# First residual layer norm moved from VectorE onto ScalarE and spread over the divide-and-conquer levels, with an earlier clear of the eigenvector buffer

A Trainium2 kernel in raw Bass, reviewed for correctness before it was run.

## The reference

~~~python
import numpy as np
import jax
import jax.numpy as jnp
def _softmax(x, axis=-1):
    return jax.nn.softmax(x, axis=axis)
def _gelu(x):
    return jax.nn.gelu(x, approximate=True)
def _silu(x):
    return jax.nn.silu(x)
def _sigmoid(x):
    return jax.nn.sigmoid(x)
def _layernorm(x, axis=-1, eps=1e-05):
    m = jnp.mean(x, axis=axis, keepdims=True)
    v = jnp.var(x, axis=axis, keepdims=True)
    return (x - m) / jnp.sqrt(v + eps)
def _scatter_add(tgt, idx, src, axis=0):
    return tgt.at[idx].add(src)
def _segment_sum(src, seg, n):
    return jax.ops.segment_sum(src, seg, n)
kernel_name = 'mk_adj_resnorm_d2_adj_r2_800468'
def setup_inputs(seed: int=0):
    np.random.seed(seed)
    _w = jnp.asarray
    def _rec_inputs():
        import jax
        import jax.numpy as jnp
        _gk = jax.random.key(seed)
        x = -0.000125 + 0.9999 * jax.random.normal(jax.random.fold_in(_gk, 1), (16, 512, 128), jnp.float32)
        _a = jax.random.bernoulli(jax.random.fold_in(_gk, 2), 0.03125, (512, 512))
        _a = jnp.logical_or(_a, jnp.swapaxes(_a, -1, -2))
        _a = jnp.logical_or(_a, jnp.eye(512, dtype=bool))
        _af = _a.astype(jnp.float32)
        _af = _af * jax.random.uniform(jax.random.fold_in(_gk, 3), (512, 512), jnp.float32, 0.05, 0.000488281)
        adj = _af
        return (x, adj)
    x, adj = _rec_inputs()
    def _L0_gnn_setup():
        import jax, jax.numpy as jnp
        import numpy as np
        B, T, D, H = (64, 1024, 128, 128)
        MAX_SKIP = 4
        def _lstm_last(Wih, Whh, bih, bhh, xs):
            N, _, Hd = xs.shape
            bias = bih + bhh
            def step(carry, x_t):
                h, c = carry
                g = x_t @ Wih.T + h @ Whh.T + bias
                i, f, gg, o = jnp.split(g, 4, axis=-1)
                c = jax.nn.sigmoid(f) * c + jax.nn.sigmoid(i) * jnp.tanh(gg)
                h = jax.nn.sigmoid(o) * jnp.tanh(c)
                return ((h, c), None)
            init = (jnp.zeros((N, Hd), xs.dtype), jnp.zeros((N, Hd), xs.dtype))
            (h_last, _), _ = jax.lax.scan(step, init, jnp.swapaxes(xs, 0, 1))
            return h_last
        key = jax.random.key(seed)
        ks = jax.random.split(key, 8)
        s = 0.05
        x = jax.random.normal(ks[0], (B, T, D), jnp.float32)
        adj = jax.random.uniform(ks[1], (T, T), jnp.float32) / T
        Wg0 = jax.random.normal(ks[2], (D, H), jnp.float32) * s
        bg0 = jnp.zeros((H,), jnp.float32)
        Wg1 = jax.random.normal(ks[3], (H, H), jnp.float32) * s
        bg1 = jnp.zeros((H,), jnp.float32)
        Wih = jax.random.normal(ks[4], (MAX_SKIP, 4 * H, H), jnp.float32) * s
        Whh = jax.random.normal(ks[5], (MAX_SKIP, 4 * H, H), jnp.float32) * s
        bih = jax.random.normal(ks[6], (MAX_SKIP, 4 * H), jnp.float32) * s
        bhh = jax.random.normal(ks[7], (MAX_SKIP, 4 * H), jnp.float32) * s
        return dict(x=x, adj=adj, Wg0=Wg0, bg0=bg0, Wg1=Wg1, bg1=bg1, Wih=Wih, Whh=Whh, bih=bih, bhh=bhh)
    _L0_gnn_all = _L0_gnn_setup()
    _L0_gnn_in = {k: v for k, v in _L0_gnn_all.items() if k in ('Wg0', 'bg0', 'Wg1', 'bg1', 'Wih', 'Whh', 'bih', 'bhh')}
    del _L0_gnn_all
    def _L1_gnn_setup():
        import jax, jax.numpy as jnp
        import numpy as np
        B, N, D_IN, HID, D_OUT = (64, 512, 128, 128, 128)
        key = jax.random.key(seed)
        kf, ka, kw1, kw2 = jax.random.split(key, 4)
        features = jax.random.normal(kf, (B, N, D_IN), dtype=jnp.float32)
        A = jax.random.uniform(ka, (N, N), dtype=jnp.float32)
        A = 0.5 * (A + A.T)
        lim1 = float(np.sqrt(6.0 / (D_IN + HID)))
        lim2 = float(np.sqrt(6.0 / (HID + D_OUT)))
        W1 = jax.random.uniform(kw1, (D_IN, HID), minval=-lim1, maxval=lim1, dtype=jnp.float32)
        b1 = jnp.zeros((HID,), jnp.float32)
        W2 = jax.random.uniform(kw2, (HID, D_OUT), minval=-lim2, maxval=lim2, dtype=jnp.float32)
        b2 = jnp.zeros((D_OUT,), jnp.float32)
        return {'features': features, 'A': A, 'W1': W1, 'b1': b1, 'W2': W2, 'b2': b2}
    _L1_gnn_all = _L1_gnn_setup()
    _L1_gnn_in = {k: v for k, v in _L1_gnn_all.items() if k in ('W1', 'b1', 'W2', 'b2')}
    del _L1_gnn_all
    return {'x': x, 'adj': adj, 'L0_gnn_Wg0': _L0_gnn_in['Wg0'], 'L0_gnn_bg0': _L0_gnn_in['bg0'], 'L0_gnn_Wg1': _L0_gnn_in['Wg1'], 'L0_gnn_bg1': _L0_gnn_in['bg1'], 'L0_gnn_Wih': _L0_gnn_in['Wih'], 'L0_gnn_Whh': _L0_gnn_in['Whh'], 'L0_gnn_bih': _L0_gnn_in['bih'], 'L0_gnn_bhh': _L0_gnn_in['bhh'], 'L1_gnn_W1': _L1_gnn_in['W1'], 'L1_gnn_b1': _L1_gnn_in['b1'], 'L1_gnn_W2': _L1_gnn_in['W2'], 'L1_gnn_b2': _L1_gnn_in['b2']}
def reference(x, adj, L0_gnn_Wg0, L0_gnn_bg0, L0_gnn_Wg1, L0_gnn_bg1, L0_gnn_Wih, L0_gnn_Whh, L0_gnn_bih, L0_gnn_bhh, L1_gnn_W1, L1_gnn_b1, L1_gnn_W2, L1_gnn_b2):
    import jax
    import jax.numpy as jnp
    def _L0_gnn_ref(x, adj, Wg0, bg0, Wg1, bg1, Wih, Whh, bih, bhh):
        import jax, jax.numpy as jnp
        import numpy as np
        B, T, D, H = (64, 1024, 128, 128)
        MAX_SKIP = 4
        def _lstm_last(Wih, Whh, bih, bhh, xs):
            N, _, Hd = xs.shape
            bias = bih + bhh
            def step(carry, x_t):
                h, c = carry
                g = x_t @ Wih.T + h @ Whh.T + bias
                i, f, gg, o = jnp.split(g, 4, axis=-1)
                c = jax.nn.sigmoid(f) * c + jax.nn.sigmoid(i) * jnp.tanh(gg)
                h = jax.nn.sigmoid(o) * jnp.tanh(c)
                return ((h, c), None)
            init = (jnp.zeros((N, Hd), xs.dtype), jnp.zeros((N, Hd), xs.dtype))
            (h_last, _), _ = jax.lax.scan(step, init, jnp.swapaxes(xs, 0, 1))
            return h_last
        h = jax.nn.relu(jnp.einsum('ts,bsh->bth', adj, x @ Wg0 + bg0))
        h = jax.nn.relu(jnp.einsum('ts,bsh->bth', adj, h @ Wg1 + bg1))
        Bv, Tv, Hd = h.shape
        for p in range(1, MAX_SKIP + 1):
            nw = Tv // p
            wins = h[:, :nw * p, :].reshape(Bv * nw, p, Hd)
            last = _lstm_last(Wih[p - 1], Whh[p - 1], bih[p - 1], bhh[p - 1], wins)
            idx = jnp.arange(nw) * p + (p - 1)
            h = h.at[:, idx, :].set(last.reshape(Bv, nw, Hd))
        return h
    def _L1_gnn_ref(features, A, W1, b1, W2, b2):
        import jax, jax.numpy as jnp
        import numpy as np
        B, N, D_IN, HID, D_OUT = (64, 512, 128, 128, 128)
        deg = jnp.sum(A, axis=0) + jnp.sum(A, axis=1) - jnp.diagonal(A)
        d_inv_sqrt = jnp.where(deg > 0, jax.lax.rsqrt(deg), 0.0)
        L = jnp.diag(deg) - A
        L_norm = d_inv_sqrt[:, None] * L * d_inv_sqrt[None, :]
        _, U = jnp.linalg.eigh(L_norm)
        agg = jnp.einsum('mn,bnd->bmd', U.T, features)
        h = jax.nn.relu(agg @ W1 + b1)
        out = h @ W2 + b2
        return jnp.einsum('nm,bmd->bnd', U, out)
    x = _layernorm(x + _L0_gnn_ref(x, adj, L0_gnn_Wg0, L0_gnn_bg0, L0_gnn_Wg1, L0_gnn_bg1, L0_gnn_Wih, L0_gnn_Whh, L0_gnn_bih, L0_gnn_bhh), axis=-1)
    x = _layernorm(x + _L1_gnn_ref(x, adj, L1_gnn_W1, L1_gnn_b1, L1_gnn_W2, L1_gnn_b2), axis=-1)
    return x
_drawn_inputs = setup_inputs
def setup_inputs(seed=0):
    import zlib
    import numpy as np
    out = dict(_drawn_inputs(seed))
    spreads = {'L0_gnn_bg0': (0.0, 0.8),
     'L0_gnn_bg1': (0.0, 0.8),
     'L1_gnn_b1': (0.0, 0.1),
     'L1_gnn_b2': (0.0, 0.1)}
    factors = {'L0_gnn_Wg0': 8.0,
     'L0_gnn_Wg1': 7.457,
     'L0_gnn_Wih': 4.328,
     'L0_gnn_Whh': 8.0,
     'L0_gnn_bih': 2.829,
     'L0_gnn_bhh': 2.899}
    for name, (base, spread) in spreads.items():
        noise = np.random.default_rng([zlib.crc32(name.encode()), seed]).standard_normal(out[name].shape)
        drawn = base * np.exp(spread * noise) if base else spread * noise
        out[name] = jnp.asarray(drawn.astype(out[name].dtype))
    for name, factor in factors.items():
        out[name] = (out[name] * factor).astype(out[name].dtype)
    return out
~~~

## The kernel before

This version passed the check below.

Parts that the change does not touch are left out, as marked.

~~~python
from contextlib import ExitStack
import concourse.bass as bass
from concourse import mybir
ALU = mybir.AluOpType
ACT = mybir.ActivationFunctionType
F32 = mybir.dt.float32
U32 = mybir.dt.uint32
I32 = mybir.dt.int32
AX = mybir.AxisListType
P = 128
N = 512
NT = N // P
LS = 16
B = 16
D = 128
GROUPS = B // NT
LB = N // LS
SWEEPS = 36
STEPS = N - 2
DEFLATION_ROUNDS = 3
ROOT_STEPS = 10
LEVELS = [32, 64, 128, 256, 512]
NB = 16
# ... lines 24 to 47 left out
PRODS, ASKS = job_counts()
def lstm_steps():
    return [(p, i, t) for p in range(1, 5) for i in range(lstm_shape(p)[3]) for t in range(p)]
STEPS_L = lstm_steps()
STEP_AT = {key: n for n, key in enumerate(STEPS_L)}
# ... lines 53 to 57 left out
PE_SHARE = {"ax": 4.0, "h1": 2.0, "z": 2.0, "h2": 5.0}
GNN_WINDOWS = 12
# ... lines 60 to 79 left out
WINDOWS = windows()
# ... lines 81 to 92 left out
REFLECTORS = reflector_steps()
# ... lines 94 to 98 left out
R_BASE = {lv: sum(len(REFLECTORS[i]) for i in range(lv)) for lv in range(len(LEVELS) + 1)}
def program(nc, x, adj, wg0, bg0, wg1, bg1, wih, whh, bih, bhh, w1, b1, w2, b2, out):
    with ExitStack() as ctx:
        def sb(name, shape, dt=F32):
            return ctx.enter_context(nc.sbuf_tensor(name, shape, dt))
        def sem(name):
            return ctx.enter_context(nc.semaphore(name))
        bank = [ctx.enter_context(nc.psum_tensor(f"bank{i}", [P, N], F32)) for i in range(8)]
# ... lines 107 to 139 left out
        warm = sb("warm", [LB, 2]); taus = sb("taus", [P, 2, NT])
        vt, vt2, mix, pole_gap = hid[:, 0:4, :], hid[:, 4:8, :], hid[:, 8:12, :], hid[:, 12:16, :]
        acols, gate_row = mix, vrow
        flatpair = pair[:].rearrange("p k s -> p (k s)")
        mrows = (flatpair[:, 0:N], flatpair[:, N:2 * N], vyrow[:], scrow[:])
        leaf_out = pair[0:LB, 0:P, :].rearrange("l (i a) b -> l i (a b)", i=LS)
        near, far, run, sines = [q[0:LB, k * LS * LS:(k + 1) * LS * LS] for q, k in ((vyrow, 0), (vyrow, 1), (scrow, 0), (scrow, 1))]
        xs = sb("xs", [P, B, NT, D]); ga = sb("ga", [P, NT, N]); gb = sb("gb", [P, NT, N])
        wg = sb("wg", [P, 4, D]); bias_rows = sb("bias_rows", [P, 3, N]); bcol = sb("bcol", [P, 2, 4, 4]); b1col = sb("b1col", [P, 1])
        stat = sb("stat", [P, 4, B * NT]); mean = sb("mean", [P, 2 * NT]); sums_ = sb("sums_", [P, 4 * NT]); pausep = sb("pausep", [P, 4])
        dif = sb("dif", [P, NT, N])
        ltm = sb("ltm", [P, NT, N]); onehot = sb("onehot", [P, NT, N])
        cols = sb("cols", [P, 40, NT]); rows = sb("rows", [P, 12, N + 8]); diag = sb("diag", [P, NT, P])
        blk = sb("blk", [P, 3, P]); fill = sb("fill", [P, 2, P]); pay = sb("pay", [P, NT, 3]); eb = sb("eb", [P, P])
        win128, win256 = degrow[:, 0:224], disrow[:, 0:192]
        lt64, lt32, e64 = degrow[:, 224:288], degrow[:, 288:320], disrow[:, 192:256]
        base_col = (c4[:, 28:29], c4[:, 29:30])
        gidx = sb("gidx", [P, NT]); g100 = sb("g100", [P, NT])
        leaf_rows = sem("leaf_rows"); leaf_in = sem("leaf_in"); root_in = sem("root_in"); root_out = sem("root_out")
        rot_ready = sem("rot_ready"); pool_link = sem("pool_link")
        leaves_done = sem("leaves_done"); vt_clear = sem("vt_clear"); vt_in = sem("vt_in"); dval_out = sem("dval_out")
        dc_ops = sem("dc_ops"); dc_prods = sem("dc_prods"); dc_sqrt = sem("dc_sqrt"); dc_root = sem("dc_root"); dc_scale = sem("dc_scale")
        vt_copied = sem("vt_copied"); mask_ops = sem("mask_ops"); mask_prods = sem("mask_prods")
        refl_ps = sem("refl_ps"); refl_sb = sem("refl_sb"); refl_low = sem("refl_low")
        dval = nc.dram_tensor("dval", (N,), F32, kind="Internal").ap()
        s_w = sem("s_w"); s_x = sem("s_x"); wt_ps = sem("wt_ps"); wt_sb = sem("wt_sb")
        adj_ps = sem("adj_ps"); adj_sb = sem("adj_sb"); lstm_link = sem("lstm_link"); lz_clear = sem("lz_clear"); sums_ps = sem("sums_ps"); sums_sb = sem("sums_sb"); ax_ps = sem("ax_ps"); ax_sb = sem("ax_sb")
        h1_ps = sem("h1_ps"); h1_sb = sem("h1_sb"); z_ps = sem("z_ps"); z_sb = sem("z_sb"); h2_ps = sem("h2_ps"); h2_sb = sem("h2_sb")
        gates_ps = sem("gates_ps"); gates_sb = sem("gates_sb"); cell_ready = sem("cell_ready"); tanh_ready = sem("tanh_ready"); state_ready = sem("state_ready")
        back_ps = sem("back_ps"); back_used = sem("back_used"); var_ready = sem("var_ready"); var_root = sem("var_root"); x1_done = sem("x1_done")
        q_ps = sem("q_ps"); q_sb = sem("q_sb"); m_h = sem("m_h"); m_hs = sem("m_hs")
        m_o = sem("m_o"); m_os = sem("m_os"); m_y = sem("m_y"); m_ys = sem("m_ys"); un_ps = sem("un_ps"); un_sb = sem("un_sb"); b_done = sem("b_done")
        room = rows[:].rearrange("p a b -> p (a b)")
        adj_t, spot = gb, room[:, 8 * N:12 * N].rearrange("p (q n) -> p q n", q=4)
        raw, gact, ax, h1, adj_sums = (dif, ga), (dif, spot), dif, lap, vrow
        cell, state, part, part2 = ga[:, 0:2, :], ga[:, 2:4, :], lap[:, 0:2, :], lap[:, 2:4, :]
        wih_t = room[:, 4 * N:8 * N].rearrange("p (q n) -> p q n", q=4)
        whh_t = room[:, 0:4 * N].rearrange("p (q n) -> p q n", q=4)
        s_in = sem("s_in"); s_const = sem("s_const"); s_pool = sem("s_pool")
        dve_link = sem("dve_link")
        pre_ops = sem("pre_ops"); pre_prods = sem("pre_prods"); sqrt_in = sem("sqrt_in"); sqrt_out = sem("sqrt_out")
        a_ready = sem("a_ready"); norm_in = sem("norm_in"); tail_link = sem("tail_link"); tail_in = sem("tail_in"); tail_ps = sem("tail_ps"); v2_ready = sem("v2_ready"); edge_ready = sem("edge_ready"); p_ready = sem("p_ready"); w0_ready = sem("w0_ready"); norm_ps = sem("norm_ps"); norm_root = sem("norm_root"); rowz_ps = sem("rowz_ps")
        y_done = sem("y_done"); x_ready = sem("x_ready"); vy_ps = sem("vy_ps"); vy_saved = sem("vy_saved"); x2_ready = sem("x2_ready"); vp_ps = sem("vp_ps")
        w_ready = sem("w_ready"); w2_ready = sem("w2_ready"); panx_ps = sem("panx_ps"); panx_sb = sem("panx_sb"); update_ps = sem("update_ps"); updated = sem("updated")
        tri_link = sem("tri_link"); turns_done = sem("turns_done"); diag_in = sem("diag_in"); diag_ps = sem("diag_ps"); s_out = sem("s_out")
        block = ctx.enter_context(nc.Block())
        @block.sync
        def _(sp):
# ... lines 188 to 190 left out
            sp.dma_start(dif[:].rearrange("p q (g k) -> p q g k", k=D), wih.rearrange("q (g p) k -> p q g k", p=P)).then_inc(s_w, 16)
            sp.dma_start(ga[:].rearrange("p q (g k) -> p q g k", k=D), whh.rearrange("q (g p) k -> p q g k", p=P)).then_inc(s_w, 16)
            for i, r in enumerate((bg0, bg1, b2)):
                for t in range(NT):
                    sp.dma_start(bias_rows[:, i, t * D:(t + 1) * D], r.partition_broadcast(P)).then_inc(s_w, 16)
            with nc.allow_non_contiguous_dma("bias vectors to columns"):
                sp.dma_start(b1col[:], b1.rearrange("(p o) -> p o", o=1)).then_inc(s_w, 16)
                sp.dma_start(bcol[:, 0, :, :], bih.rearrange("q (g p) -> p q g", p=P)).then_inc(s_w, 16)
                sp.dma_start(bcol[:, 1, :, :], bhh.rearrange("q (g p) -> p q g", p=P)).then_inc(s_w, 16)
            sp.dma_start(xs[:], x.rearrange("b (t p) d -> p b t d", p=P)).then_inc(s_x, 16)
            sp.wait_ge(leaf_rows, 1)
            sp.dma_start(ld[:], junk[0:1, :]).then_inc(leaf_in, 16)
# ... lines 203 to 212 left out
            for g in range(GROUPS):
                for t in range(NT):
                    sp.wait_ge(b_done, NT * g + t + 1)
                    sp.dma_start(out[4 * g:4 * g + 4, t * P:(t + 1) * P, :].rearrange("b p d -> p b d"), xs[:, 4 * g:4 * g + 4, t, :]).then_inc(s_out, 16)
            sp.wait_ge(s_out, 16 * NT * GROUPS)
        @block.gpsimd
        def _(pool):
            pool.memset(ident[:], 0.0).then_inc(s_pool, 1)
            pool.memset(ones[:], 1.0).then_inc(s_const, 1)
            pool.iota(iotai[:], pattern=[[1, N]], base=0, channel_multiplier=0).then_inc(s_const, 1)
            pool.iota(pidxi[:], pattern=[[1, 1]], base=0, channel_multiplier=1).then_inc(s_const, 1)
            pool.wait_ge(s_pool, 1)
            pool.affine_select(out=ident[:], in_=ident[:], compare_op=ALU.not_equal, fill=1.0, base=0,
                               pattern=[[-1, P]], channel_multiplier=1).then_inc(s_const, 1)
            n = [0]
            def link(ins):
                n[0] += 1
                ins.then_inc(pool_link, 1)
                pool.wait_ge(pool_link, n[0])
            pool.memset(lz[:], 0.0)
            pool.memset(zero[:], 0.0)
            link(pool.memset(lzr[:], 0.0))
            pool.memset(lzr[:].rearrange("l r j -> l (r j)")[:, 0:LS * LS:LS + 1], 1.0)
            link(pool.memset(lz[:].rearrange("l r j -> l (r j)")[:, LS - 1:LS * LS - 1:LS - 1], 1.0))
            pool.memset(spare[:, 0:1], 0.0).then_inc(lz_clear, 1)
            linked = 0
            for k in range(STEPS):
                t0 = (k + 1) // P
                pool.wait_ge(a_ready, k + 1)
                if k:
                    pool.wait_ge(tail_ps, k)
                pool.tensor_tensor(sq[:, 0, t0:], acols[:, t0:, k], ltm[:, t0:, k + 1], ALU.mult).then_inc(tail_link, 1)
                linked += 1
                pool.wait_ge(tail_link, linked)
                if t0 == NT - 1:
                    pool.tensor_tensor(xn[:, 2:3], sq[:, 0, t0:], sq[:, 0, t0:], ALU.mult).then_inc(tail_in, 1)
                else:
                    pool.tensor_tensor(sq[:, 1, t0:], sq[:, 0, t0:], sq[:, 0, t0:], ALU.mult).then_inc(tail_link, 1)
                    linked += 1
                    for t in range(t0 + 1, NT - 1):
                        pool.wait_ge(tail_link, linked)
                        pool.tensor_tensor(sq[:, 1, t:t + 1], sq[:, 1, t:t + 1], sq[:, 1, t - 1:t], ALU.add).then_inc(tail_link, 1)
                        linked += 1
                    pool.wait_ge(tail_link, linked)
                    pool.tensor_tensor(xn[:, 2:3], sq[:, 1, NT - 1:], sq[:, 1, NT - 2:NT - 1], ALU.add).then_inc(tail_in, 1)
            pool.wait_ge(turns_done, 1)
            pool.tensor_copy(leaf_out, lz[:, :, ::-1].rearrange("l r j -> l j r")).then_inc(leaves_done, 1)
            pool.wait_ge(back_ps, B)
            pool.memset(vt, 0.0).then_inc(vt_clear, 1)
            for p in range(NT):
                pool.wait_ge(refl_sb, R_BASE[1] + p + 1)
                pool.tensor_tensor(lap[:, p, P:2 * P], lap[:, p, 0:P], ltm[:, 0, 0:P], ALU.mult).then_inc(refl_low, 1)
        @block.scalar
        def _(act):
            for t in range(NT):
                act.wait_ge(adj_ps, t + 1)
                act.activation(adj_t[:, t, :], bank[4 + t][:], ACT.Copy).then_inc(adj_sb, 1)
            act.wait_ge(sqrt_in, 1)
            act.activation(sc[:, 0:1], degrow[:, 0:1], ACT.Sqrt)
            act.activation(disrow[:], degrow[:], ACT.Sqrt).then_inc(sqrt_out, 1)
            for i in range(2):
                for q in range(4):
                    act.wait_ge(wt_ps, 4 * i + q + 1)
                    act.activation((wih_t[:, q, :], whh_t[:, q, :])[i], bank[(2, 3, 5, 6)[q]][:], ACT.Copy).then_inc(wt_sb, 1)
            for k in range(STEPS):
                t0, j = (k + 1) // P, k % NB
                T = NT - t0
                act.wait_ge(norm_ps, k + 1)
                act.activation(ts[:, 0:1], bank[0][:, 0:1], ACT.Sqrt).then_inc(norm_root, 1)
                if k:
                    act.wait_ge(w_ready, k)
# ... lines 284 to 291 left out
                act.activation(swap[:, t0:, j, 0], vcols[:, t0:, k], ACT.Copy)
                act.activation(pan[:, t0:, :, j, 1], vcols[:, t0:, k].unsqueeze(2).to_broadcast([P, T, 4]), ACT.Copy).then_inc(v2_ready, 1)
                act.wait_ge(p_ready, k + 1)
                act.activation(w0[:, t0:], pcol[:, t0:], ACT.Copy, scale=tau_row[:, k:k + 1]).then_inc(w0_ready, 1)
                act.wait_ge(a_ready, k + 2)
                act.activation(vyrow[:, k:k + 1], bank[3][:, 0:1], ACT.Copy).then_inc(vy_saved, 1)
# ... lines 298 to 314 left out
            def lstm(n):
                p, i, t = STEPS_L[n]
                cs = slice(0, lstm_shape(p)[2])
                for h in range(2):
# ... lines 319 to 321 left out
                    for q in range(4):
                        if q == 1 and t == 0:
                            continue
                        m = act.activation(gact[h][:, q, cs], bank[4 * h + q][:, cs], ACT.Tanh if q == 2 else ACT.Sigmoid, bias=bcol[:, 0, p - 1, q:q + 1])
                    m.then_inc(gates_sb, 1)
                for h in range(2):
# ... lines 328 to 335 left out
            act.wait_ge(sums_ps, 1)
            act.activation(adj_sums[0:1, :], bank[0][0:1, :], ACT.Copy).then_inc(sums_sb, 1)
            for w in range(SWEEPS):
                act.wait_ge(root_in, 3 * w + 1)
                act.activation(lq[:, 14:16], lq[:, 12:14], ACT.Sqrt).then_inc(root_out, 1)
                act.wait_ge(root_in, 3 * w + 2)
                act.activation(bh[:, 1:2], bh[:, 0:1], ACT.Sqrt).then_inc(root_out, 1)
                if w < len(WINDOWS):
                    window(w)
                if w < len(WINDOWS) and isinstance(WINDOWS[w][-1], int):
                    act.activation(warm[:, 1:2], warm[:, 0:1], ACT.Sqrt)
                act.wait_ge(root_in, 3 * w + 3)
                act.activation(qr[:], qs[:], ACT.Sqrt).then_inc(root_out, 1)
            for w in range(SWEEPS, len(WINDOWS)):
                window(w)
            act.wait_ge(var_ready, 1)
            act.activation(stat[:, 1, :], stat[:, 0, :], ACT.Sqrt).then_inc(var_root, 1)
            def reflectors(lv):
                for n, step in enumerate(REFLECTORS[lv]):
                    what, p = step[0], step[1]
                    act.wait_ge(refl_ps, R_BASE[lv] + n + 1)
                    b = bank[4 + p]
                    if what == "gram":
                        m = act.activation(lap[:, p, 0:P], b[:, 0:P], ACT.Copy, scale=taus[:, 1, p:p + 1])
                    if what == "start":
                        act.activation(lap[:, p, 0:P], b[:, 0:P], ACT.Copy)
                        m = act.activation(lap[:, p, 2 * P:3 * P], b[:, 2 * P:3 * P], ACT.Copy)
                    if what == "square":
                        m = act.activation(lap[:, p, 0:2 * P], b[:, 0:2 * P], ACT.Copy)
                    if what == "grow":
                        m = act.activation(lap[:, p, 2 * P:3 * P], b[:, 2 * P:3 * P], ACT.Copy)
                    if what == "across":
                        m = act.activation(mrows[p][:, p * P:], b[:, p * P:], ACT.Copy, scale=taus[:, 0, p:p + 1])
                    if what == "block":
                        m = act.activation(mrows[p][:, p * P:], b[:, p * P:], ACT.Copy, scale=-1.0)
                    if what == "front":
                        m = act.activation(junk[:, p * P:], bank[4][:, p * P:], ACT.Copy)
# ... lines 373 to 381 left out
            def copy_vt(lv, n, job, dst):
                act.wait_ge(dc_prods, PRODS[lv, job])
                W = max(n, P)
                for t in range(NT):
                    g = t * P // W * W
                    m = act.activation(dst[:, t, g:g + W], bank[4 + t][:, 0:W], ACT.Copy)
                m.then_inc(vt_copied, 1)
            for lv, n in enumerate(LEVELS):
                F = N if n == N else n if folded(n) else NT * n
                copy_vt(lv, n, "turn1", vt2)
                act.wait_ge(dc_sqrt, lv * 2 + 1)
                act.activation(rows[:, 11, 1:1 + F], rows[:, 7, 1:1 + F], ACT.Sqrt).then_inc(dc_root, 1)
                copy_vt(lv, n, "turn2", vt)
                copy_vt(lv, n, "turn3", vt2)
                reflectors(lv)
                act.wait_ge(dc_sqrt, lv * 2 + 2)
                act.activation(cols[:, 31, :], cols[:, 30, :], ACT.Sqrt).then_inc(dc_root, 1)
                act.wait_ge(dc_prods, PRODS[lv, "nrm"])
                act.activation(cols[:, 31, :], bank[1][:, 36:40], ACT.Sqrt).then_inc(dc_root, 1)
                act.wait_ge(dc_prods, PRODS[lv, "turn4"])
                act.wait_ge(dc_scale, lv + 1)
                W = max(n, P)
                for t in range(NT):
                    g = t * P // W * W
                    m = act.activation(vt[:, t, g:g + W], bank[4 + t][:, 0:W], ACT.Copy, scale=cols[:, 35, t:t + 1])
                m.then_inc(vt_copied, 1)
            for t in range(2):
                act.wait_ge(un_ps, t + 1)
                act.activation(vt2[:, t, :], bank[4 + t][:], ACT.Copy).then_inc(un_sb, 1)
            def keep_q(g):
                for j in range(NT):
                    act.wait_ge(q_ps, 4 * g + j + 1)
                    act.activation(ga[:, j, :], bank[j][:], ACT.Copy).then_inc(q_sb, 1)
            keep_q(0)
            for g in range(GROUPS):
                for j in range(NT):
                    act.wait_ge(m_h, 4 * g + j + 1)
                    act.activation(lap[:, j, :], bank[4 + j][:], ACT.Relu, bias=b1col[:]).then_inc(m_hs, 1)
                if g:
                    act.wait_ge(var_ready, g + 1)
                    act.activation(stat[:, 1, 16 * g - 16:16 * g], stat[:, 0, 16 * g - 16:16 * g], ACT.Sqrt).then_inc(var_root, 1)
                if g + 1 < GROUPS:
                    keep_q(g + 1)
            act.wait_ge(var_ready, GROUPS + 1)
            act.activation(stat[:, 1, 48:64], stat[:, 0, 48:64], ACT.Sqrt).then_inc(var_root, 1)
        @block.tensor
        def _(pe):
# ... lines 429 to 557 left out
            for g in range(GROUPS):
                for j in range(NT):
                    if g > 1:
                        pe.wait_ge(back_used, 4 * (g - 2) + j + 1)
                    for t in range(NT):
                        m = pe.transpose(bank[4 * (g % 2) + j][:, t * P:(t + 1) * P], hid[:, 4 * g + j, t * P:(t + 1) * P], ident[:])
                    m.then_inc(back_ps, 1)
            pe.wait_ge(back_used, B)
            def cell_of(into, *pairs):
                for i, (a, b) in enumerate(pairs):
# ... lines 568 to 613 left out
            for lv, n in enumerate(LEVELS):
# ... lines 615 to 683 left out
                else:
                    for mt in range(0, NT, wt):
                        for kt in range(mt, mt + wt):
                            m = pe.matmul(bank[1][:, 32 + mt:32 + mt + wt], mask, cols[:, 11, kt:kt + 1].to_broadcast([P, wt]),
                                          start=(kt == mt), stop=(kt == mt + wt - 1))
                m.then_inc(dc_prods, 1)
                spread(diag, bank[0], "org")
                pe.wait_ge(dc_ops, ASKS[lv, "turn2"])
                turn(gb, vt2, 4 * lv + 1)
                turn(ga, vt, 4 * lv + 2)
                reflectors(lv)
                spread(wide, bank[2], "off")
                pe.wait_ge(dc_ops, ASKS[lv, "nrm"])
                by = gb if n < P else mix
                for mt in range(NT):
                    g = mt // wt * wt
                    for kt in range(g, g + wt):
                        m = pe.matmul(bank[1][:, 36 + mt:37 + mt], dif[:, kt, (mt - g) * P:(mt - g + 1) * P], ones[:, 0:1],
                                      start=(kt == g), stop=(kt == g + wt - 1))
                m.then_inc(dc_prods, 1)
                if REFLECTORS[lv]:
                    pe.wait_ge(refl_sb, R_BASE[lv + 1])
                turn(by, vt2, 4 * lv + 3)
            pe.wait_ge(vt_copied, 4 * len(LEVELS))
            for t in range(NT):
                for u in range(NT):
                    m = pe.transpose(bank[4 + t][:, u * P:(u + 1) * P], vt[:, u, t * P:(t + 1) * P], ident[:])
                m.then_inc(un_ps, 1)
            pe.wait_ge(un_sb, NT)
            pe.wait_ge(x1_done, GROUPS)
            def to_spectrum(g):
                for j in range(NT):
                    if g:
                        pe.wait_ge(q_sb, 4 * (g - 1) + j + 1)
                    for t in range(NT):
                        m = pe.matmul(bank[j][:], xs[:, 4 * g + j, t, :], vt2[:, t, :], start=(t == 0), stop=(t == NT - 1))
                    m.then_inc(q_ps, 1)
            to_spectrum(0)
            for g in range(GROUPS):
                for j in range(NT):
                    pe.wait_ge(q_sb, 4 * g + j + 1)
                    if g:
                        pe.wait_ge(m_ys, 4 * (g - 1) + j + 1)
                    pe.matmul(bank[4 + j][:], wg[:, 2, :], ga[:, j, :], start=True, stop=True).then_inc(m_h, 1)
                if g + 1 < GROUPS:
                    to_spectrum(g + 1)
                for j in range(NT):
# ... lines 731 to 740 left out
        def _(dve):
            V = nc.vector
# ... lines 743 to 946 left out
            link(V.tensor_tensor(junk[:, b], junk[:, b], tail[:, a], ALU.subtract))
            V.memset(sc[:, 4:5], 0.0).then_inc(leaf_rows, 1)
            for i in range(2):
                n = LEVELS[i]
# ... lines 951 to 953 left out
                link(V.tensor_scalar(eb[:], wide[:, 0, :], pidx[:], None, ALU.is_equal))
                V.memset(sc[:, 6:7], 0.0).then_inc(mask_ops, 1)
                dve.wait_ge(mask_prods, i + 1)
                link(V.tensor_copy(blk[:, i, :], bank[0][:, 0:P]))
# ... lines 958 to 1005 left out
            M = LS - 1
# ... lines 1007 to 1244 left out
                mark(V.copy_predicated(es, one, qg[:, 5, 0:M]))
                b = mark(V.tensor_copy(was[:, 1, 0:M], mask2))
                since(b)
            for n in range(M):
                rotation_block(n, SWEEPS - 1)
                since(cnt[0])
            V.memset(sc[:, 6:7], 0.0).then_inc(turns_done, 1)
            V.memset(sc[:, 7:8], 0.0).then_inc(leaves_done, 1)
            dve.wait_ge(s_x, 16)
            for g in range(GROUPS):
                for j in range(NT):
                    dve.wait_ge(back_ps, 4 * g + j + 1)
                    r = xs[:, 4 * g + j, :, :].rearrange("p t d -> p (t d)")
                    V.tensor_tensor(r, r, bank[4 * (g % 2) + j][:], ALU.add).then_inc(back_used, 1)
            dve.wait_ge(back_used, B)
            def across(i, g):
                return stat[:, i, 16 * g:16 * g + 16].unsqueeze(2).to_broadcast([P, 16, D])
            def nodes(g):
                return xs[:, 4 * g:4 * g + 4, :, :].rearrange("p b t d -> p (b t) d")
            for g in range(GROUPS):
                m = V.tensor_reduce(stat[:, 0, 16 * g:16 * g + 16], nodes(g), AX.X, ALU.add)
            link(m)
            link(V.tensor_scalar(stat[:, 1, :], stat[:, 0, :], 1.0 / D, None, ALU.mult))
            for g in range(GROUPS):
                m = V.tensor_tensor(nodes(g), nodes(g), across(1, g), ALU.subtract)
            link(m)
            squares = [q.rearrange("p a (t d) -> p (a t) d", d=D) for q in (dif[:], ga[:], gb[:], pole_gap)]
            for g in range(GROUPS):
                m = V.tensor_tensor(squares[g], nodes(g), nodes(g), ALU.mult)
            link(m)
            for g in range(GROUPS):
                m = V.tensor_reduce(stat[:, 2, 16 * g:16 * g + 16], squares[g], AX.X, ALU.add)
            link(m)
            link(V.tensor_scalar(stat[:, 0, :], stat[:, 2, :], 1.0 / D, 1e-5, ALU.mult, ALU.add))
            V.memset(sc[:, 30:31], 0.0).then_inc(var_ready, 1)
            dve.wait_ge(var_root, 1)
            link(V.reciprocal(stat[:, 3, :], stat[:, 1, :]))
            link(V.tensor_tensor(stat[:, 3, :], stat[:, 3, :], stat[:, 0, :], ALU.mult))
            link(V.tensor_tensor(stat[:, 3, :], stat[:, 3, :], stat[:, 1, :], ALU.add))
            link(V.tensor_scalar(stat[:, 3, :], stat[:, 3, :], 0.5, None, ALU.mult))
            link(V.reciprocal(stat[:, 3, :], stat[:, 3, :]))
            for g in range(GROUPS):
                V.tensor_tensor(nodes(g), nodes(g), across(3, g), ALU.mult).then_inc(x1_done, 1)
            dve.wait_ge(x1_done, GROUPS)
            dve.wait_ge(vt_in, 16 * (LB + 1))
            asked = [0]
            def put(ins):
                cnt[0] += 1
                ins.then_inc(dve_link, 1)
                return cnt[0]
            def after(at):
                dve.wait_ge(dve_link, at)
            def ask(lv, job, ins):
                asked[0] += 1
                assert ASKS[lv, job] == asked[0], (lv, job)
                ins.then_inc(dc_ops, 1)
            def got(lv, job):
                dve.wait_ge(dc_prods, PRODS[lv, job])
            def C(i, t=None):
                return cols[:, i, :] if t is None else cols[:, i, t:t + 1]
            D_, Z_, LIVE, KEY, RHO, TOL = range(6)
            link(V.memset(rows[:], 0.0))
            for lv, n in enumerate(LEVELS):
                wt = max(n, P) // P
                groups, every = NT // wt, P * wt // NT
                narrow, flat = n < P, n < P
                tiles = range(NT)
                blocks = N // n
                F = N if n == N else n if folded(n) else NT * n
                FT = NT * n if narrow else N
                ia, ib = slice(n // 2 - 1, N, n), slice(n // 2, N, n)
                em = pick[:].unsqueeze(1) if n == 32 else e64.unsqueeze(1) if n == 64 else onehot[:, 0:wt, 0:n]
                lt = lt32.unsqueeze(1) if n == 32 else lt64.unsqueeze(1) if n == 64 else ltm[:, 0:wt, 0:n]
                emb = em.unsqueeze(1).to_broadcast([P, groups, wt, n])
# ... lines 1319 to 1334 left out
                def seed(col, seeds):
                    w = min(n, P)
                    e = em[:, 0, :] if narrow else ident[:]
                    return V.tensor_tensor(seeds[:, :, 0:w], e.unsqueeze(1).to_broadcast([P, NT, w]), C(col).unsqueeze(2).to_broadcast([P, NT, w]), ALU.mult)
                def full(src, dst):
                    k = P // n
                    return V.tensor_tensor(dst[:, :, 0:P].rearrange("p t (k j) -> p t k j", j=n),
                                           src[:, 0, 0:NT * n].rearrange("p (t j) -> p t j", j=n).unsqueeze(2).to_broadcast([P, NT, k, n]),
                                           blk[:, lv, 0:P:n].unsqueeze(1).unsqueeze(3).to_broadcast([P, NT, k, n]), ALU.mult)
                def rank(job):
                    kr = bank[0][:, 0:FT]
                    for t in tiles:
                        m = V.scalar_tensor_tensor(mat_t(dif, t), row_t(kr, t), C(KEY, t), lt[:, t % wt, :], ALU.is_equal, ALU.mult)
                    after(put(m))
                    for t in tiles:
                        m = V.scalar_tensor_tensor(mat_t(mix, t), row_t(kr, t), C(KEY, t), mat_t(dif, t), ALU.is_lt, ALU.add, accum_out=C(7, t))
                    after(put(m))
                    if narrow:
                        link(V.tensor_scalar(C(7), C(7), base_col[lv], None, ALU.add))
                    if n <= P:
                        m = V.tensor_tensor(ga[:, :, 0:P], iota[:, 0:P].unsqueeze(1).to_broadcast([P, NT, P]), C(7).unsqueeze(2).to_broadcast([P, NT, P]),
                                            ALU.is_equal)
                    else:
                        for t in tiles:
                            m = V.tensor_scalar(ga[:, t, 0:n], iota[:, 0:n], C(7, t), None, ALU.is_equal)
                    ask(lv, job, m)
                def sorted_in(job):
                    got(lv, job)
                    link(V.tensor_copy(cols[:, 0:4, :], bank[1][:, 0:16].rearrange("p (t c) -> p c t", c=4)))
                link(V.tensor_scalar(C(8), C(D_), shift[:, 0:1], None, ALU.add))
                ask(lv, "top", seed(8, diag))
                signs = sc[:, 10:10 + blocks]
                V.tensor_scalar(signs, off_row[:, ia], 0.0, 0.5, ALU.is_ge, ALU.subtract)
                V.tensor_copy(C(KEY), g100[:])
                if narrow:
                    k = P // n
                    link(V.scalar_tensor_tensor(tz[:, :, 0:k], tail[:, ia].rearrange("p (t k) -> p t k", k=k), 2.0,
                                                blk[:, lv, 0:P:n].unsqueeze(1).to_broadcast([P, NT, k]), ALU.mult, ALU.mult))
                    link(V.tensor_reduce(C(RHO), tz[:, :, 0:k], AX.X, ALU.add))
                else:
                    link(V.tensor_scalar(C(RHO).rearrange("p (a b) -> p a b", b=wt), tail[:, ia].unsqueeze(2).to_broadcast([P, groups, wt]), 2.0, None, ALU.mult))
                got(lv, "top")
                V.tensor_reduce(c4[:, 0:groups], bank[0][:, 0:FT].rearrange("p (a j) -> p a j", j=n), AX.X, ALU.max, apply_absolute_value=True)
                if lv:
                    dve.wait_ge(vt_copied, 4 * lv)
                link(V.tensor_tensor(yz[:, :, 0:blocks], vt[:, :, ib], signs.unsqueeze(1).to_broadcast([P, NT, blocks]), ALU.mult))
                link(V.scalar_tensor_tensor(yz[:, :, 16:16 + blocks], vt[:, :, ia], 0.5, yz[:, :, 0:blocks], ALU.mult, ALU.add))
                link(V.tensor_reduce(C(6), yz[:, :, 16:16 + blocks], AX.X, ALU.add))
                link(V.tensor_scalar(C(Z_), C(6), 2.0 ** 0.5, None, ALU.mult))
                ask(lv, "zed", seed(Z_, wide))
                link(V.tensor_tensor(C(6), C(Z_), C(RHO), ALU.mult))
                link(V.scalar_tensor_tensor(C(8), C(6), -1.0, C(6), ALU.mult, ALU.max))
                got(lv, "zed")
                link(V.tensor_reduce(c4[:, 4:4 + groups], bank[2][:, 0:FT].rearrange("p (a j) -> p a j", j=n), AX.X, ALU.max, apply_absolute_value=True))
                link(V.tensor_tensor(c4[:, 0:groups], c4[:, 0:groups], c4[:, 4:4 + groups], ALU.max))
                link(V.tensor_scalar(C(TOL).rearrange("p (a b) -> p a b", b=wt), c4[:, 0:groups].unsqueeze(2).to_broadcast([P, groups, wt]), 2.0 ** -21, None, ALU.mult))
                link(V.tensor_tensor(C(LIVE), C(8), C(TOL), ALU.is_gt))
                V.tensor_tensor(C(6), C(TOL), C(TOL), ALU.mult)
# ... lines 1393 to 1448 left out
                link(V.tensor_scalar(Q(7), Q(7), 1e-36, None, ALU.max))
                V.memset(sc[:, 9:10], 0.0).then_inc(dc_sqrt, 1)
                a = put(V.tensor_tensor(Q(0), Q(2, 1), Q(9), ALU.subtract))
                after(a)
# ... lines 1453 to 1664 left out
                link(V.tensor_scalar(C(30), C(30), 1e-35, None, ALU.max))
                V.memset(sc[:, 9:10], 0.0).then_inc(dc_sqrt, 1)
                V.reciprocal(mat(mix), mat(pole_gap))
                link(V.tensor_tensor(C(28), C(28), C(LIVE), ALU.mult))
# ... lines 1669 to 1694 left out
                link(V.tensor_scalar(C(29), C(29), 0.5, None, ALU.mult))
                V.reciprocal(C(35), C(29)).then_inc(dc_scale, 1)
                dve.wait_ge(dc_scale, lv + 1)
            assert asked[0] == max(ASKS.values())
# ... lines 1699 to 1707 left out
            def deliver(g):
                dve.wait_ge(var_root, g + 2)
                link(V.reciprocal(all_of(3, g), all_of(1, g)))
                link(V.tensor_tensor(all_of(3, g), all_of(3, g), all_of(0, g), ALU.mult))
# ... lines 1712 to 1717 left out
            for g in range(GROUPS):
# ... lines 1719 to 1724 left out
                for t in range(NT):
# ... lines 1726 to 1735 left out
                    link(V.tensor_scalar(some(0, g, t), some(2, g, t), 1.0 / D, 1e-5, ALU.mult, ALU.add))
                V.memset(sc[:, 30:31], 0.0).then_inc(var_ready, 1)
            deliver(GROUPS - 1)
INPUTS = ['x', 'adj', 'L0_gnn_Wg0', 'L0_gnn_bg0', 'L0_gnn_Wg1', 'L0_gnn_bg1', 'L0_gnn_Wih', 'L0_gnn_Whh', 'L0_gnn_bih', 'L0_gnn_bhh',
          'L1_gnn_W1', 'L1_gnn_b1', 'L1_gnn_W2', 'L1_gnn_b2']
def kernel(**inputs):
# ... lines 1742 to 1746 left out
    for name in INPUTS:
        a = np.ascontiguousarray(inputs[name])
        arrays[f"in_{name}"] = a
        args.append(nc.dram_tensor(f"in_{name}", a.shape, mybir.dt.from_np(a.dtype), kind="ExternalInput").ap())
    args.append(nc.dram_tensor("out_x", (16, 512, 128), F32, kind="ExternalOutput").ap())
# ... lines 1752 to 1755 left out
~~~

## The change

The layer norm after the first GNN used to run as one block on VectorE before the eigenvector merge could begin. This version gives the sums, centred squares, variance and final scale-and-shift to ScalarE, one piece per merge level 0 to 3. VectorE keeps only the short reciprocal refinement at level 3. GpSimd also clears `vt` as soon as the transposes that read those tiles are done, so the leaf eigenvectors can be loaded sooner.

~~~diff
--- before.py
+++ after.py
@@ -165,9 +165,9 @@
         s_w = sem("s_w"); s_x = sem("s_x"); wt_ps = sem("wt_ps"); wt_sb = sem("wt_sb")
         adj_ps = sem("adj_ps"); adj_sb = sem("adj_sb"); lstm_link = sem("lstm_link"); lz_clear = sem("lz_clear"); sums_ps = sem("sums_ps"); sums_sb = sem("sums_sb"); ax_ps = sem("ax_ps"); ax_sb = sem("ax_sb")
         h1_ps = sem("h1_ps"); h1_sb = sem("h1_sb"); z_ps = sem("z_ps"); z_sb = sem("z_sb"); h2_ps = sem("h2_ps"); h2_sb = sem("h2_sb")
         gates_ps = sem("gates_ps"); gates_sb = sem("gates_sb"); cell_ready = sem("cell_ready"); tanh_ready = sem("tanh_ready"); state_ready = sem("state_ready")
-        back_ps = sem("back_ps"); back_used = sem("back_used"); var_ready = sem("var_ready"); var_root = sem("var_root"); x1_done = sem("x1_done")
+        back_ps = sem("back_ps"); back_used = sem("back_used"); var_ready = sem("var_ready"); var_root = sem("var_root"); x1_done = sem("x1_done"); x1_in = sem("x1_in"); x1_link = sem("x1_link")
         q_ps = sem("q_ps"); q_sb = sem("q_sb"); m_h = sem("m_h"); m_hs = sem("m_hs")
         m_o = sem("m_o"); m_os = sem("m_os"); m_y = sem("m_y"); m_ys = sem("m_ys"); un_ps = sem("un_ps"); un_sb = sem("un_sb"); b_done = sem("b_done")
         room = rows[:].rearrange("p a b -> p (a b)")
         adj_t, spot = gb, room[:, 8 * N:12 * N].rearrange("p (q n) -> p q n", q=4)
@@ -256,9 +256,9 @@
                     pool.wait_ge(tail_link, linked)
                     pool.tensor_tensor(xn[:, 2:3], sq[:, 1, NT - 1:], sq[:, 1, NT - 2:NT - 1], ALU.add).then_inc(tail_in, 1)
             pool.wait_ge(turns_done, 1)
             pool.tensor_copy(leaf_out, lz[:, :, ::-1].rearrange("l r j -> l j r")).then_inc(leaves_done, 1)
-            pool.wait_ge(back_ps, B)
+            pool.wait_ge(back_ps, NT)
             pool.memset(vt, 0.0).then_inc(vt_clear, 1)
             for p in range(NT):
                 pool.wait_ge(refl_sb, R_BASE[1] + p + 1)
                 pool.tensor_tensor(lap[:, p, P:2 * P], lap[:, p, 0:P], ltm[:, 0, 0:P], ALU.mult).then_inc(refl_low, 1)
@@ -347,10 +347,29 @@
                 act.wait_ge(root_in, 3 * w + 3)
                 act.activation(qr[:], qs[:], ACT.Sqrt).then_inc(root_out, 1)
             for w in range(SWEEPS, len(WINDOWS)):
                 window(w)
-            act.wait_ge(var_ready, 1)
-            act.activation(stat[:, 1, :], stat[:, 0, :], ACT.Sqrt).then_inc(var_root, 1)
+            def first_norm(lv):
+                tiles = [(b, t, stat[:, :, NT * b + t:NT * b + t + 1]) for b in range(B) for t in range(NT)]
+                if lv == 0:
+                    act.wait_ge(x1_in, 1)
+                    for b, t, m in tiles:
+                        act.activation(vrow[:, 0:D], xs[:, b, t, :], ACT.Copy, accum_out=m[:, 0, :]).then_inc(x1_link, 1)
+                if lv == 1:
+                    act.wait_ge(x1_link, 64)
+                    act.activation(stat[:, 1, :], stat[:, 0, :], ACT.Copy, scale=-1.0 / D).then_inc(x1_link, 1)
+                    act.wait_ge(x1_link, 65)
+                    for b, t, m in tiles:
+                        act.activation(vrow[:, 0:D], xs[:, b, t, :], ACT.Square, bias=m[:, 1, :], accum_out=m[:, 2, :]).then_inc(x1_link, 1)
+                if lv == 2:
+                    act.wait_ge(x1_link, 129)
+                    act.activation(stat[:, 2, :], stat[:, 2, :], ACT.Copy, scale=1.0 / D, bias=1e-5).then_inc(x1_link, 1)
+                    act.wait_ge(x1_link, 130)
+                    act.activation(stat[:, 0, :], stat[:, 2, :], ACT.Sqrt).then_inc(var_root, 1)
+                if lv == 3:
+                    act.wait_ge(var_ready, 1)
+                    for b, t, m in tiles:
+                        act.activation(xs[:, b, t, :], xs[:, b, t, :], ACT.Identity, bias=m[:, 1, :], scale=m[:, 3, :]).then_inc(x1_done, 1)
             def reflectors(lv):
                 for n, step in enumerate(REFLECTORS[lv]):
                     what, p = step[0], step[1]
                     act.wait_ge(refl_ps, R_BASE[lv] + n + 1)
@@ -393,8 +412,9 @@
                 act.activation(rows[:, 11, 1:1 + F], rows[:, 7, 1:1 + F], ACT.Sqrt).then_inc(dc_root, 1)
                 copy_vt(lv, n, "turn2", vt)
                 copy_vt(lv, n, "turn3", vt2)
                 reflectors(lv)
+                first_norm(lv)
                 act.wait_ge(dc_sqrt, lv * 2 + 2)
                 act.activation(cols[:, 31, :], cols[:, 30, :], ACT.Sqrt).then_inc(dc_root, 1)
                 act.wait_ge(dc_prods, PRODS[lv, "nrm"])
                 act.activation(cols[:, 31, :], bank[1][:, 36:40], ACT.Sqrt).then_inc(dc_root, 1)
@@ -709,9 +729,9 @@
                 for u in range(NT):
                     m = pe.transpose(bank[4 + t][:, u * P:(u + 1) * P], vt[:, u, t * P:(t + 1) * P], ident[:])
                 m.then_inc(un_ps, 1)
             pe.wait_ge(un_sb, NT)
-            pe.wait_ge(x1_done, GROUPS)
+            pe.wait_ge(x1_done, B * NT)
             def to_spectrum(g):
                 for j in range(NT):
                     if g:
                         pe.wait_ge(q_sb, 4 * (g - 1) + j + 1)
@@ -1256,37 +1276,9 @@
                     dve.wait_ge(back_ps, 4 * g + j + 1)
                     r = xs[:, 4 * g + j, :, :].rearrange("p t d -> p (t d)")
                     V.tensor_tensor(r, r, bank[4 * (g % 2) + j][:], ALU.add).then_inc(back_used, 1)
             dve.wait_ge(back_used, B)
-            def across(i, g):
-                return stat[:, i, 16 * g:16 * g + 16].unsqueeze(2).to_broadcast([P, 16, D])
-            def nodes(g):
-                return xs[:, 4 * g:4 * g + 4, :, :].rearrange("p b t d -> p (b t) d")
-            for g in range(GROUPS):
-                m = V.tensor_reduce(stat[:, 0, 16 * g:16 * g + 16], nodes(g), AX.X, ALU.add)
-            link(m)
-            link(V.tensor_scalar(stat[:, 1, :], stat[:, 0, :], 1.0 / D, None, ALU.mult))
-            for g in range(GROUPS):
-                m = V.tensor_tensor(nodes(g), nodes(g), across(1, g), ALU.subtract)
-            link(m)
-            squares = [q.rearrange("p a (t d) -> p (a t) d", d=D) for q in (dif[:], ga[:], gb[:], pole_gap)]
-            for g in range(GROUPS):
-                m = V.tensor_tensor(squares[g], nodes(g), nodes(g), ALU.mult)
-            link(m)
-            for g in range(GROUPS):
-                m = V.tensor_reduce(stat[:, 2, 16 * g:16 * g + 16], squares[g], AX.X, ALU.add)
-            link(m)
-            link(V.tensor_scalar(stat[:, 0, :], stat[:, 2, :], 1.0 / D, 1e-5, ALU.mult, ALU.add))
-            V.memset(sc[:, 30:31], 0.0).then_inc(var_ready, 1)
-            dve.wait_ge(var_root, 1)
-            link(V.reciprocal(stat[:, 3, :], stat[:, 1, :]))
-            link(V.tensor_tensor(stat[:, 3, :], stat[:, 3, :], stat[:, 0, :], ALU.mult))
-            link(V.tensor_tensor(stat[:, 3, :], stat[:, 3, :], stat[:, 1, :], ALU.add))
-            link(V.tensor_scalar(stat[:, 3, :], stat[:, 3, :], 0.5, None, ALU.mult))
-            link(V.reciprocal(stat[:, 3, :], stat[:, 3, :]))
-            for g in range(GROUPS):
-                V.tensor_tensor(nodes(g), nodes(g), across(3, g), ALU.mult).then_inc(x1_done, 1)
-            dve.wait_ge(x1_done, GROUPS)
+            V.memset(sc[:, 29:30], 0.0).then_inc(x1_in, 1)
             dve.wait_ge(vt_in, 16 * (LB + 1))
             asked = [0]
             def put(ins):
                 cnt[0] += 1
@@ -1362,8 +1354,16 @@
                     got(lv, job)
                     link(V.tensor_copy(cols[:, 0:4, :], bank[1][:, 0:16].rearrange("p (t c) -> p c t", c=4)))
                 link(V.tensor_scalar(C(8), C(D_), shift[:, 0:1], None, ALU.add))
                 ask(lv, "top", seed(8, diag))
+                if lv == 3:
+                    dve.wait_ge(var_root, 1)
+                    link(V.reciprocal(stat[:, 3, :], stat[:, 0, :]))
+                    link(V.tensor_tensor(stat[:, 3, :], stat[:, 3, :], stat[:, 2, :], ALU.mult))
+                    link(V.tensor_tensor(stat[:, 3, :], stat[:, 3, :], stat[:, 0, :], ALU.add))
+                    link(V.tensor_scalar(stat[:, 3, :], stat[:, 3, :], 0.5, None, ALU.mult))
+                    link(V.reciprocal(stat[:, 3, :], stat[:, 3, :]))
+                    V.tensor_tensor(stat[:, 1, :], stat[:, 1, :], stat[:, 3, :], ALU.mult).then_inc(var_ready, 1)
                 signs = sc[:, 10:10 + blocks]
                 V.tensor_scalar(signs, off_row[:, ia], 0.0, 0.5, ALU.is_ge, ALU.subtract)
                 V.tensor_copy(C(KEY), g100[:])
                 if narrow:
~~~

## The check

The check is the build for the chip, then a run in the instruction-level simulator with its race detector on. The run must end, and the outputs must be finite and agree with the reference within bounds. The ways it can end:

A. it passes
B. a data race: two accesses to the same memory (SBUF, PSUM or DRAM) that nothing orders, a PSUM bank conflict among them
C. a semaphore race: a wait that different increments can meet, or an increment or clear that is not ordered with a wait and can change what the wait sees
D. deadlock or hang: instructions wait on each other for ever, whether the build finds the cycle, the simulator stops, or the run times out
E. NaN or inf turns up in an output or on the way
F. wrong values: finite, but they differ from the reference by more than the check allows
G. a read of memory that was never written or still holds another tile's data, or an access out of bounds
H. the build refuses the kernel: no space, an operand or instruction that the hardware rules do not allow, or a check of the builder such as low-precision accumulation
I. the chip stops the program with an error

## The review, before the run

**Counts.**
- `x1_link` gets 64 increments at level 0, one at level 1 (65), 64 more (129) and one at level 2 (130). The waits are 64, 65, 129 and 130, so each needs exactly the increments issued before it, all on ScalarE.
- `x1_done` gets 64 increments, and TensorE waits for `B * NT` = 64.
- `var_root` and `var_ready` still rise by one each in this phase, so the later waits `g + 2`, `g + 1` and `GROUPS + 1` keep their meaning.
- Two more semaphores bring the visible total to about one hundred, below the 256 on the core, of which some are reserved.

**Deadlock.**
- `x1_in` is raised before VectorE enters the merge, so level 0 on ScalarE cannot block it.
- ScalarE raises `var_root` at level 2, ahead of its last `dc_root` increments of that level. VectorE asks for it only at level 3.
- VectorE raises `var_ready` early in level 3, after `ask(lv, "top", ...)`. ScalarE reaches its wait after `reflectors(3)`. No cycle.

**`xs`.**
- The sixteen residual adds finish before `dve.wait_ge(back_used, B)`, and the memset carrying `x1_in` follows. ScalarE reads and rewrites `xs` only after that.
- TensorE reads `xs` again after `x1_done` 64. The final VectorE work appears to depend on TensorE products issued later still.

**`stat`.**
- The accumulator outputs land in separate columns. Waits precede every dependent ScalarE read, including the bias column read by `ACT.Square`.
- VectorE reads rows 0, 1 and 2 after `var_root`. Its last write, row 1, carries `var_ready`, which ScalarE waits for.

**`vt`.** It is `hid[:, 0:4, :]`. The transposes with g = 0 read exactly those tiles and give `back_ps` 4. TensorE completes in order and has no further wait on `hid` inside that loop, so `back_ps >= NT` suffices. The vector load follows through `vt_clear`.

**Ordering that was removed.**
- VectorE no longer waits for ScalarE's first `var_root` before `V.memset(rows[:], 0.0)`, and `rows` holds `spot`, `wih_t` and `whh_t`.
- TensorE's weight reads precede `back_ps`, which VectorE waits for sixteen times.
- ScalarE's last gate and tanh writes are consumed by VectorE's state update before the transposes. The order survives transitively, though the tanh lines are hidden.
- ScalarE's merge work begins behind `dc_prods`, which is downstream of VectorE.

**Arithmetic.**
- Row 1 is minus the mean, and row 2 is the sum of squares over 128 plus 1e-5. Row 0 is its root.
- VectorE forms 1/(0.5(v/s + s)), then row 1 becomes minus mean times that factor. Identity with scale row 3 and bias row 1 is the layer norm. The centred two-pass variance avoids cancellation.
- If the immediate bias on Copy had no effect, the error would be about 5e-6 relative for unit variance.
- Accumulator outputs are fp32 `[P, 1]` and bias and scale columns are `[P, 1]`. No PSUM bank is newly touched.

**Least trust: `vrow[:, 0:D]`.**
- It is the throwaway output of 128 activations, and within each batch of 64 no wait separates one write from the next. Nothing reads these values, and ScalarE is strict FIFO, so the overwrites are harmless in hardware. They pass only if the detector accepts in-order overwrites by one engine. The visible code has no unsynchronised precedent, and GpSimd links its overlapping clears of `lz` and `lzr`.
- `vrow` also carries the aliases `gate_row` and `adj_sums`. The latter is dead by the merge. The former seems to belong to the earlier tridiagonal phase, but its uses are hidden.

**Smaller doubts.** `sc[:, 29:30]` must be free; visible uses are low columns, `signs` in 10 to 25, and 30. The deleted helpers `across` and `nodes` must not be used in the hidden final section, which visibly uses `all_of` and `some`.

The dependent reads are all waited for, and the dump overwrites are in order and unread. Passing is the likelier result, with the dump buffer the main exposure.

Chances: A 57, B 26, C 1, D 2, E 2, F 4, G 2, H 5, I 1.

Forecast: A

## The result

The version failed with a data race.

~~~text
RaceCondition: Single-core race (core 0)
WRITE(vrow) without proper synchronization with prior op WRITE(vrow) which is Activation instruction #4181, but this WRITE is only synchronized with Activation instructions through #4176.
Prior Instruction I-11456 : ACT Activation wait:S[x1_in]>=1 out=[dt.float32@vrow_set:[[512, 128], [1, 128]], dt.float32@stat_set:[[256, 128], [1, 1]]] in=[dt.float32@xs_set:[[8192, 128], [1, 128]], 0, 1, 0] func=ActivationFunctionType.Copy  update:S[x1_link]++1
Current Instruction I-11457 : ACT Activation out=[dt.float32@vrow_set:[[512, 128], [1, 128]], dt.float32@stat_set+1:[[256, 128], [1, 1]]] in=[dt.float32@xs_set+128:[[8192, 128], [1, 128]], 0, 1, 0] func=ActivationFunctionType.Copy  update:S[x1_link]++1
~~~

## The repair

A later version passed the same check. Against the failing version:

~~~diff
--- before.py
+++ after.py
@@ -346,26 +346,30 @@
                     act.activation(warm[:, 1:2], warm[:, 0:1], ACT.Sqrt)
                 act.wait_ge(root_in, 3 * w + 3)
                 act.activation(qr[:], qs[:], ACT.Sqrt).then_inc(root_out, 1)
             for w in range(SWEEPS, len(WINDOWS)):
                 window(w)
             def first_norm(lv):
                 tiles = [(b, t, stat[:, :, NT * b + t:NT * b + t + 1]) for b in range(B) for t in range(NT)]
                 if lv == 0:
                     act.wait_ge(x1_in, 1)
-                    for b, t, m in tiles:
-                        act.activation(vrow[:, 0:D], xs[:, b, t, :], ACT.Copy, accum_out=m[:, 0, :]).then_inc(x1_link, 1)
+                    for n, (b, t, m) in enumerate(tiles):
+                        if n >= NT:
+                            act.wait_ge(x1_link, n - 3)
+                        act.activation(vrow[:, t * D:(t + 1) * D], xs[:, b, t, :], ACT.Copy, accum_out=m[:, 0, :]).then_inc(x1_link, 1)
                 if lv == 1:
                     act.wait_ge(x1_link, 64)
                     act.activation(stat[:, 1, :], stat[:, 0, :], ACT.Copy, scale=-1.0 / D).then_inc(x1_link, 1)
                     act.wait_ge(x1_link, 65)
-                    for b, t, m in tiles:
-                        act.activation(vrow[:, 0:D], xs[:, b, t, :], ACT.Square, bias=m[:, 1, :], accum_out=m[:, 2, :]).then_inc(x1_link, 1)
+                    for n, (b, t, m) in enumerate(tiles):
+                        if n >= NT:
+                            act.wait_ge(x1_link, 65 + n - 3)
+                        act.activation(vrow[:, t * D:(t + 1) * D], xs[:, b, t, :], ACT.Square, bias=m[:, 1, :], accum_out=m[:, 2, :]).then_inc(x1_link, 1)
                 if lv == 2:
                     act.wait_ge(x1_link, 129)
                     act.activation(stat[:, 2, :], stat[:, 2, :], ACT.Copy, scale=1.0 / D, bias=1e-5).then_inc(x1_link, 1)
                     act.wait_ge(x1_link, 130)
                     act.activation(stat[:, 0, :], stat[:, 2, :], ACT.Sqrt).then_inc(var_root, 1)
                 if lv == 3:
                     act.wait_ge(var_ready, 1)
                     for b, t, m in tiles:
                         act.activation(xs[:, b, t, :], xs[:, b, t, :], ACT.Identity, bias=m[:, 1, :], scale=m[:, 3, :]).then_inc(x1_done, 1)
~~~

## Which parts matter

Each of these was run through the same check:

- only the part of the repair at lines 355 to 356 (from `for b, t, m in tiles:`) of the failing version: failed with a data race, as before
- only the part of the repair at lines 361 to 362 (from `for b, t, m in tiles:`) of the failing version: failed with a data race, as before

## Why

**The fault.** At level 0 the failing version runs this body 64 times under `for b, t, m in tiles:`:

`act.activation(vrow[:, 0:D], xs[:, b, t, :], ACT.Copy, accum_out=m[:, 0, :]).then_inc(x1_link, 1)`

Only the accumulator output is wanted. The full-width output is a throwaway, and every trip sends it to the same 128 columns of `vrow`. Each trip raises `x1_link`, but ScalarE waits for nothing inside the loop. Its next wait on that semaphore is `act.wait_ge(x1_link, 64)` at level 1.

**The message, counted out.** The prior instruction carries `wait:S[x1_in]>=1`, reads `xs` at offset 0 and accumulates into `stat` at offset 0. That is the first trip, with b = 0 and t = 0. The current instruction carries no wait, reads `xs` at offset 128 and accumulates into `stat+1`. With D = 128 and the index `NT * b + t`, that is the second trip, b = 0 and t = 1.

Both write the same range of `vrow`. The second is known to follow ScalarE's instructions only through #4176, and the first is #4181. The detector does not take program order on ScalarE as ordering two writes, so it reports the first pair it meets.

**The second site.** The level 1 loop has the same shape, with `ACT.Square` writing `vrow[:, 0:D]` 64 times and no wait between trips.

**The repair.** Each loop gets the same two edits.
- The dump becomes `vrow[:, t * D:(t + 1) * D]`. Since t cycles through four values, a slice is written again only four trips later. The tool's row pitch for `vrow` is 512, so four slices of 128 fill it exactly.
- From trip `n >= NT` on, ScalarE waits first. At level 0, trip n - 4 leaves `x1_link` at n - 3, which is the awaited value. At level 1 the count starts from 65, so the value is `65 + n - 3`.

The first four trips at level 1 need no wait of their own. The waits for 64 and 65 already cover every level 0 write.

**What the part runs decide.** Repairing only the level 0 loop still fails with a data race, and repairing only the level 1 loop still fails with one. Both loops are therefore faulty and both edits are needed. The messages of those two runs are not printed, so the exact pair each reported is not shown. The unrepaired loop is the evident place.

**What has nothing to do with it.** The repair leaves unchanged the `x1_in` hand-over, the earlier `vt` clear at `back_ps >= NT`, the VectorE refinement at level 3, the level 2 steps and the final `ACT.Identity` loop. The Identity loop needs no such wait, because each trip writes its own slice of `xs`.

**Cure or silence.** The repair adds a real order between the overlapping writes. In the visible code no instruction reads the dumped values, so, as far as that code shows, the order protects nothing in the result; it makes the program one that the detector can prove.

Keeping one slice and waiting for the previous trip should satisfy the detector too, with less overlap (not run). Four slices with no waits should only move the report to the fifth trip (not run).

## On a chip

Most likely only the checker objects: no visible line reads the dumped values, each accumulator output has its own column, and the Trainium skill, "TensorE: Matmul & The Clock Gate", calls ScalarE's queue strict FIFO. This rests on that page and the visible code; no chip run is shown, and some uses of `vrow` through `gate_row` are in lines left out.

## The review in hindsight

The review found the exact buffer and loops, gave B 26, and then forecast A.

The step that went wrong is "ScalarE is strict FIFO, so the overwrites are harmless in hardware. They pass only if the detector accepts in-order overwrites by one engine." The first sentence answers a question about the chip. The second names the question that decides the check, and it was left open and then counted towards passing.

The review's next sentence pointed to the answer: no unsynchronised precedent, and GpSimd's linked clears. `link(pool.memset(lzr[:], 0.0))` waits before the next memset overwrites part of `lzr` on the same engine, for a pure write after write. The deleted VectorE code likewise calls `link` between dependent steps. A kernel that pays for such waits within one engine points to a detector that demands them. Here 63 pairs of consecutive trips per loop had none.

The semaphore totals, the absence of deadlock, the `vt` clear and the arithmetic were judged sound, and the later version passed with all of them unchanged.

## What to carry to other kernels

When an instruction is kept only for its accumulator output, treat its throwaway output as a real write. If a loop sends it to one place with no wait or explicit drain between trips, this race detector reports write against write, even on one in-order engine and even if nothing reads the data. Rotate the dump over k slices and wait for the trip k back before a slice is used again. Check every loop of the same shape: here repairing either one alone still failed.
